# A change to a kernel

A Trainium2 kernel in Tile. Each change is traced through the code before it is run; then its result is given, and at the end why.

## The inputs

The reference program's inputs, by name, type and shape:

~~~text
x: float32 [64, 256, 320]
ctx_2048: float32 [64, 77, 512]
fside_S_0: float32 [256]
L0_xattn_Wq: float32 [320, 320]
L0_xattn_Wk: float32 [320, 512]
L0_xattn_Wv: float32 [320, 512]
L0_xattn_Wk_ip: float32 [320, 512]
L0_xattn_Wv_ip: float32 [320, 512]
L0_xattn_Wo: float32 [320, 320]
L0_xattn_bo: float32 [320]
L1_xattn_W_q: float32 [320, 320]
L1_xattn_W_k: float32 [512, 320]
L1_xattn_W_v: float32 [512, 320]
L1_xattn_W_k_ip: float32 [512, 320]
L1_xattn_W_v_ip: float32 [512, 320]
L1_xattn_W_out: float32 [320, 320]
L1_xattn_b_out: float32 [320]
~~~

## The kernel

This version passes the check below.

~~~python
from contextlib import ExitStack
import concourse.bass as bass
import concourse.tile as tile
from concourse import mybir
from concourse.masks import make_identity
from concourse._compat import with_exitstack
F32 = mybir.dt.float32
AF = mybir.ActivationFunctionType
ALU = mybir.AluOpType
AX = mybir.AxisListType
PSUM = bass.MemoryType.PSUM
H = 20
D = 16
C = 320
E = 512
S = 256
T = 77
NIP = 4
TT = T - NIP
P = 128
KE = E // P
PAD = 32
CP = H * PAD
CH = ((0, 128), (128, 128), (256, 64))
HALF = 64
CK = C + HALF
UNITS = ((0, 0), (0, 1), (1, 0), (1, 1), (2, 0))
SCALE = D**-0.5
SEM = 0.5
EPS = 1e-12
@with_exitstack
def tile_two_cross_attentions(ctx: ExitStack, tc: tile.TileContext, a: dict, out: bass.AP):
    nc = tc.nc
    x_in, c_in, cip_in = a["x"], a["ctx"], a["ctx_ip"]
    NB = x_in.shape[1] // S
    NP = NB // 2
    S2 = 2 * S
    const = ctx.enter_context(tc.tile_pool(name="const", bufs=1))
    big = ctx.enter_context(tc.tile_pool(name="big", bufs=2))
    xp = ctx.enter_context(tc.tile_pool(name="xp", bufs=3))
    ptp = ctx.enter_context(tc.tile_pool(name="ptp", bufs=6))
    sp = ctx.enter_context(tc.tile_pool(name="sp", bufs=4))
    small = ctx.enter_context(tc.tile_pool(name="small", bufs=4))
    psc = ctx.enter_context(tc.tile_pool(name="psc", bufs=2, space=PSUM))
    ptr = ctx.enter_context(tc.tile_pool(name="ptr", bufs=2, space=PSUM))
    pms = ctx.enter_context(tc.tile_pool(name="pms", bufs=2, space=PSUM))
    def load_chan(name):
        w = const.tile([P, 3, C], F32, tag=name, name=name)
        for i, (c0, n) in enumerate(CH):
            nc.sync.dma_start(w[:n, i, :], a[name][c0 : c0 + n, :])
        return w
    def load_ctx_weight(name, into=None):
        w = const.tile([P, KE, C], F32, tag=name, name=name) if into is None else into
        nc.sync.dma_start(w, a[name].rearrange("(k p) c -> p k c", p=P))
        return w
    def load_key_weight(name, into=None):
        w = const.tile([P, KE, CK], F32, tag=name, name=name) if into is None else into
        rows = a[name].rearrange("(k p) c -> p k c", p=P)
        nc.sync.dma_start(w[:, :, :C], rows)
        nc.sync.dma_start(w[:, :, C:], rows[:, :, C - HALF :])
        return w
    def load_out(name):
        w = const.tile([P, 3, C], F32, tag=name, name=name)
        for h in range(H):
            r = h % 8 * D
            nc.sync.dma_start(w[r : r + D, h // 8, :], a[name][h * PAD : h * PAD + D, :])
        return w
    def load_bias(name):
        w = const.tile([P, 3], F32, tag=name, name=name)
        for i, (c0, n) in enumerate(CH):
            nc.sync.dma_start(w[:n, i : i + 1], a[name][c0 : c0 + n, :])
        return w
    def load_pair(p):
        ct = big.tile([P, KE, 2, T], F32, tag="ct", name=f"ct{p}", bufs=3)
        nc.sync.dma_start(
            ct.rearrange("p k b t -> p k (b t)"),
            c_in[:, 2 * p * T : 2 * (p + 1) * T].rearrange("(k p) t -> p k t", p=P),
        )
        xt = xp.tile([P, 3, S2], F32, tag="x", name=f"x{p}")
        for i, (c0, n) in enumerate(CH):
            nc.sync.dma_start(xt[:n, i, :], x_in[c0 : c0 + n, p * S2 : (p + 1) * S2])
        return ct, xt
    wk, wv, wq, wo, bo = [None] * 2, [None] * 2, [None] * 2, [None] * 2, [None] * 2
    wk[0] = load_key_weight("wk0")
    loaded = {0: load_pair(0)}
    wq[0], wv[0] = load_chan("wq0"), load_ctx_weight("wv0")
    wo[0], bo[0] = load_out("wo0"), load_bias("bo0")
    stage = big.tile([P, 5 * S2], F32, tag="aT", name="stage")
    wkip = stage[:, : KE * CK].rearrange("p (k c) -> p k c", c=CK)
    cip = stage[:, KE * CK : KE * (CK + NIP * NB)].rearrange("p (k t) -> p k t", k=KE)
    load_key_weight("wkip1", wkip)
    nc.sync.dma_start(cip, cip_in.rearrange("(k p) t -> p k t", p=P))
    wk[1], wq[1], wv[1] = load_key_weight("wk1"), load_chan("wq1"), load_ctx_weight("wv1")
    wvip = load_ctx_weight("wvip1")
    wo[1], bo[1] = load_out("wo1"), load_bias("bo1")
    smask = const.tile([P, 2], F32, tag="smask", name="smask")
    nc.sync.dma_start(smask, a["smask"])
    ident = const.tile([P, P], F32, tag="ident", name="ident")
    make_identity(nc, ident)
    ones = const.tile([P, P], F32, tag="ones", name="ones")
    nc.vector.memset(ones, 1.0)
    def blocks(name, rows, n, width):
        m = const.tile([P, n], F32, tag=name, name=name)
        nc.gpsimd.memset(m, 1.0)
        nc.gpsimd.affine_select(
            out=m[:rows], in_=m[:rows], pattern=[[-width, n]], compare_op=ALU.is_ge,
            fill=0.0, base=0, channel_multiplier=1,
        )
        nc.gpsimd.affine_select(
            out=m[:rows], in_=m[:rows], pattern=[[width, n]], compare_op=ALU.is_ge,
            fill=0.0, base=width - 1, channel_multiplier=-1,
        )
        return m
    head_mask = blocks("head_mask", P, 8, D)
    nc.gpsimd.tensor_add(head_mask[:, :4], head_mask[:, :4], head_mask[:, 4:])
    ip_mask = blocks("ip_mask", H * NIP, H, NIP)
    vpad = [
        [const.tile([T, H // 2, 3, D], F32, tag=f"v{i}{b}", name=f"v{i}{b}") for b in range(2)] for i in range(2)
    ]
    vip_bd = [const.tile([H * NIP, C], F32, tag=f"vip{b}", name=f"vip{b}") for b in range(2)]
    for t in (*vpad[0], *vpad[1]):
        nc.vector.memset(t, 0.0)
    kipT = const.tile([P, 3, NIP * NB], F32, tag="kipT", name="kipT")
    rip = const.tile([P, NIP * NB], F32, tag="rip", name="rip")
    def image_tokens():
        for i in range(3):
            ps = pms.tile([P, 512], F32, tag="ms", name=f"kip_ps{i}")
            for k in range(KE):
                nc.tensor.matmul(
                    ps[:, : NIP * NB], wkip[:, k, i * P : (i + 1) * P], cip[:, k, :],
                    start=(k == 0), stop=(k == KE - 1),
                )
            nc.scalar.copy(kipT[:, i, :], ps[:, : NIP * NB])
        sq = big.tile([P, KE, NIP * NB], F32, tag="aT", name="cip_sq")
        nc.vector.tensor_mul(sq, cip, cip)
        ps = pms.tile([P, 512], F32, tag="ms", name="ss_ps")
        for k in range(KE):
            nc.tensor.matmul(ps[:, : NIP * NB], ones, sq[:, k, :], start=(k == 0), stop=(k == KE - 1))
        nc.vector.tensor_scalar_max(rip, ps[:, : NIP * NB], EPS * EPS)
        nc.scalar.activation(rip, rip, AF.Sqrt)
        nc.vector.reciprocal(rip, rip)
    def keys(l, p, ct):
        nt = (T, TT)[l]
        kT = big.tile([P, 3, 2, T], F32, tag=f"kT{l}", name=f"kT{l}_{p}")
        for i in range(3):
            ps = pms.tile([P, 512], F32, tag="ms", name=f"k_ps{l}_{p}_{i}")
            pv = ps[:, : 2 * nt].rearrange("p (b t) -> p b t", b=2)
            for k in range(KE):
                nc.tensor.matmul(
                    pv, wk[l][:, k, i * P : (i + 1) * P], ct[:, k, :, :nt],
                    start=(k == 0), stop=(k == KE - 1),
                )
            nc.scalar.copy(kT[:, i, :, :nt], pv)
        if l:
            nc.gpsimd.tensor_copy(
                kT[:, :, :, nt:],
                kipT[:, :, 2 * p * NIP : 2 * (p + 1) * NIP].rearrange("p i (b t) -> p i b t", b=2),
            )
        return kT
    def keys_by_head(l, p, b, kT):
        kbd = big.tile([P, 3, 4, T], F32, tag="kbd", name=f"kbd{l}_{p}_{b}", bufs=4)
        full = [P, 3, 4, T]
        nc.gpsimd.tensor_tensor(
            kbd,
            kT[:, :, b, :].unsqueeze(2).broadcast_to(full),
            head_mask[:, :4].unsqueeze(1).unsqueeze(3).broadcast_to(full),
            ALU.mult,
        )
        return kbd
    def values(l, p, b, ct):
        nt = (T, TT)[l]
        ps = pms.tile([P, 512], F32, tag="ms", name=f"v_ps{l}_{p}_{b}")
        for k in range(KE):
            nc.tensor.matmul(ps[:nt, :C], ct[:, k, b, :nt], wv[l][:, k, :], start=(k == 0), stop=(k == KE - 1))
        for e in range(2):
            nc.scalar.copy(
                vpad[l][b][:nt, :, 2 * e, :], ps[:nt, :C].rearrange("p (j e d) -> p j e d", e=2, d=D)[:, :, e, :]
            )
    def image_values(p, b, ct):
        n = H * NIP
        rep = small.tile([P, KE, H, NIP], F32, tag="rep", name=f"rep{p}_{b}", bufs=1)
        nc.gpsimd.tensor_copy(rep, ct[:, :, b, TT:].unsqueeze(2).broadcast_to([P, KE, H, NIP]))
        ps = pms.tile([P, 512], F32, tag="ms", name=f"vip_ps{p}_{b}")
        for k in range(KE):
            nc.tensor.matmul(
                ps[:n, :C], rep[:, k].rearrange("p h t -> p (h t)"), wvip[:, k, :],
                start=(k == 0), stop=(k == KE - 1),
            )
        nc.vector.tensor_mul(
            vip_bd[b].rearrange("p (h d) -> p h d", d=D),
            ps[:n, :C].rearrange("p (h d) -> p h d", d=D),
            ip_mask[:n].unsqueeze(2).broadcast_to([n, H, D]),
        )
    def gram(p, b, ct):
        ps = pms.tile([P, 512], F32, tag="ms", name=f"g_ps{p}_{b}")
        for k in range(KE):
            nc.tensor.matmul(ps[:TT, :T], ct[:, k, b, :TT], ct[:, k, b, :], start=(k == 0), stop=(k == KE - 1))
        g = small.tile([TT, T], F32, tag="gram", name=f"gram{p}_{b}", bufs=3)
        nc.vector.tensor_copy(g[:, :TT], ps[:TT, :TT])
        t0 = (2 * p + b) * NIP
        nc.vector.tensor_mul(g[:, TT:], ps[:TT, TT:T], rip[:TT, t0 : t0 + NIP])
        return g
    def queries(l, p, xt):
        qT = big.tile([P, 2, S2], F32, tag="q", name=f"q{l}_{p}")
        q2 = big.tile([P, 2, P], F32, tag="q2", name=f"q2{l}_{p}")
        for m in range(2):
            ps = pms.tile([P, 512], F32, tag="ms", name=f"q_ps{l}_{p}_{m}")
            for i, (_, kn) in enumerate(CH):
                nc.tensor.matmul(
                    ps, wq[l][:kn, i, m * P : (m + 1) * P], xt[:kn, i, :], start=(i == 0), stop=(i == 2)
                )
            nc.scalar.copy(qT[:, m, :], ps)
        ps = pms.tile([P, 512], F32, tag="ms", name=f"q_ps{l}_{p}_2")
        for i, (_, kn) in enumerate(CH):
            for s in range(2):
                nc.tensor.matmul(
                    ps[s * HALF : (s + 1) * HALF, :S].rearrange("p (b t) -> p b t", b=2),
                    wq[l][:kn, i, C - HALF :],
                    xt[:kn, i, :].rearrange("p (b s t) -> p b s t", b=2, s=2)[:, :, s, :],
                    start=(i == 0), stop=(i == 2),
                )
        nc.scalar.copy(q2.rearrange("p b t -> p (b t)"), ps[:, :S])
        return qT, q2
    def eight(t, b, u):
        part, s = UNITS[u]
        if part == 2:
            return t[:, b, :, 16:]
        return t[:, b, s, 8 * part : 8 * part + 8].rearrange("p (j g) ... -> p j g ...", j=2)
    def softmax(l, p, b, u, q, kbd, att):
        nt = (T, TT)[l]
        name = f"{l}_{p}_{b}{u}"
        part, s = UNITS[u]
        ps = psc.tile([P, 2, 512], F32, tag="sc", name=f"sc{name}")
        for j in range(2):
            r0, t0 = j * HALF, b * S + s * P
            rows = q[1][r0 : r0 + HALF, b, :] if part == 2 else q[0][r0 : r0 + HALF, part, t0 : t0 + P]
            nc.tensor.matmul(
                ps[:, j, : 4 * T], rows, kbd[r0 : r0 + HALF, part].rearrange("p g t -> p (g t)"),
                start=True, stop=True,
            )
        sc = ps[:, :, : 4 * T].rearrange("p j (g t) -> p j g t", t=T)
        mx = small.tile([P, 2, 4], F32, tag="mx", name=f"mx{name}")
        nc.vector.tensor_reduce(mx, sc[:, :, :, :nt], AX.X, ALU.max)
        w = sp.tile([P, 2, 4, T], F32, tag="w", name=f"w{name}")
        wt = w[:, :, :, :nt]
        full = [P, 2, 4, nt]
        nc.vector.tensor_tensor(wt, sc[:, :, :, :nt], mx.unsqueeze(3).broadcast_to(full), ALU.subtract)
        if l:
            nc.scalar.copy(eight(att, b, u), sc[:, :, :, nt:])
        nc.scalar.activation(wt, wt, AF.Exp, scale=SCALE)
        sm = small.tile([P, 2, 4], F32, tag="sm", name=f"sm{name}")
        nc.vector.tensor_reduce(sm, wt, AX.X, ALU.add)
        nc.vector.reciprocal(sm, sm)
        nc.gpsimd.tensor_tensor(wt, wt, sm.unsqueeze(3).broadcast_to(full), ALU.mult)
        return w
    def transposed(l, p, b, u, w, pts):
        nt = (T, TT)[l]
        part, s = UNITS[u]
        if part not in pts:
            pts[part] = ptp.tile([T, 8, S], F32, tag="pt", name=f"pt{l}_{p}_{b}_{part}")
        for j in range(2):
            ps = ptr.tile([P, 4, P], F32, tag="tr", name=f"tr{l}_{p}_{b}{u}_{j}")
            for i in range(4):
                nc.tensor.transpose(ps[:nt, i, :], w[:, j, i, :nt], ident)
            h0, at = (0, j) if part == 2 else (4 * j, s)
            nc.scalar.copy(pts[part][:nt, h0 : h0 + 4, at * P : (at + 1) * P], ps[:nt])
    def semantics(p, b, u, w, pts, g_sb, num, nrm):
        part, s = UNITS[u]
        ps = psc.tile([P, 2, 512], F32, tag="sc", name=f"sem{p}_{b}{u}")
        for j in range(2):
            for i in range(4):
                h, at = (i, j) if part == 2 else (4 * j + i, s)
                nc.tensor.matmul(
                    ps[:, j, i * T : (i + 1) * T], pts[part][:TT, h, at * P : (at + 1) * P], g_sb,
                    start=True, stop=True,
                )
        sm = ps[:, :, : 4 * T].rearrange("p j (g t) -> p j g t", t=T)
        nc.scalar.copy(eight(num, b, u), sm[:, :, :, TT:])
        prod = sp.tile([P, 2, 4, TT], F32, tag="prod", name=f"prod{p}_{b}{u}", bufs=1)
        nc.vector.tensor_tensor(prod, sm[:, :, :, :TT], w[:, :, :, :TT], ALU.mult)
        nc.vector.tensor_reduce(eight(nrm, b, u), prod, AX.X, ALU.add)
    def attend(l, p, b, part, pts, aT):
        nt, n = (T, TT)[l], CH[part][1]
        ps = pms.tile([P, 512], F32, tag="ms", name=f"pv{l}_{p}_{b}_{part}")
        for e in range(2):
            for j in range(n // PAD):
                nc.tensor.matmul(
                    ps[j * PAD : (j + 1) * PAD, :S],
                    vpad[l][b][:nt, 4 * part + j, e : e + 2, :].rearrange("p e d -> p (e d)"),
                    pts[part][:nt, 2 * j + e, :],
                    start=(e == 0), stop=(e == 1),
                )
        nc.scalar.copy(aT[:n, part, b * S : (b + 1) * S], ps[:n, :S])
    def image_weights(p, att, num, nrm):
        flat = "p b s h t -> p (b s h) t"
        r = nrm.rearrange("p b s h -> p (b s h)")
        nc.vector.tensor_scalar_max(r, r, EPS * EPS)
        nc.scalar.activation(r, r, AF.Sqrt)
        nc.vector.reciprocal(r, r)
        n3, a3 = num.rearrange(flat), att.rearrange(flat)
        full = [P, 4 * H, NIP]
        nc.vector.tensor_mul(n3, n3, r.unsqueeze(2).broadcast_to(full))
        nc.vector.scalar_tensor_tensor(n3, n3, SEM / SCALE, a3, ALU.mult, ALU.add)
        mx = small.tile([P, 4 * H], F32, tag="imx", name=f"imx{p}", bufs=2)
        nc.vector.tensor_reduce(mx, n3, AX.X, ALU.max)
        nc.vector.tensor_sub(n3, n3, mx.unsqueeze(2).broadcast_to(full))
        nc.scalar.activation(n3, n3, AF.Exp, scale=SCALE)
        nc.vector.tensor_reduce(mx, n3, AX.X, ALU.add)
        nc.vector.reciprocal(mx, mx)
        m4 = mx.rearrange("p (b s h) -> p b s h", b=2, s=2)
        nc.vector.tensor_mul(m4, m4, smask.unsqueeze(1).unsqueeze(3).broadcast_to([P, 2, 2, H]))
        nc.vector.tensor_mul(n3, n3, mx.unsqueeze(2).broadcast_to(full))
    def image_transposed(p, num):
        n = H * NIP
        ps = ptr.tile([P, 4, P], F32, tag="tr", name=f"itr{p}")
        for b in range(2):
            for s in range(2):
                nc.tensor.transpose(ps[:n, 2 * b + s, :], num[:, b, s].rearrange("p h t -> p (h t)"), ident)
        wT = big.tile([n, S2], F32, tag="iwT", name=f"iwT{p}", bufs=1)
        nc.scalar.copy(wT, ps[:n].rearrange("p j t -> p (j t)"))
        return wT
    def image_attend(p, wT, aT):
        for i, (c0, n) in enumerate(CH):
            ps = pms.tile([P, 512], F32, tag="ms", name=f"ipv{p}_{i}")
            for b in range(2):
                nc.tensor.matmul(
                    ps[:n, b * S : (b + 1) * S], vip_bd[b][:, c0 : c0 + n],
                    wT[:, b * S : (b + 1) * S], start=True, stop=True,
                )
            nc.vector.tensor_add(aT[:n, i, :], ps[:n], aT[:n, i, :])
    def project(l, p, aT, xt):
        for m, (c0, n) in enumerate(CH):
            ps = pms.tile([P, 512], F32, tag="ms", name=f"o_ps{l}_{p}_{m}")
            for k, (_, kn) in enumerate(CH):
                nc.tensor.matmul(ps[:n], wo[l][:kn, k, c0 : c0 + n], aT[:kn, k, :], start=(k == 0), stop=(k == 2))
            nc.vector.scalar_tensor_tensor(
                xt[:n, m, :], ps[:n], bo[l][:n, m : m + 1], xt[:n, m, :], ALU.add, ALU.add
            )
    def layer(l, p):
        ct, xt = loaded[p]
        kT = keys(l, p, ct)
        kbd = [keys_by_head(l, p, 0, kT), None]
        yield
        for b in range(2):
            values(l, p, b, ct)
        att = num = nrm = g_sb = None
        if l:
            for b in range(2):
                image_values(p, b, ct)
            g_sb = [gram(p, b, ct) for b in range(2)]
            att = small.tile([P, 2, 2, H, NIP], F32, tag="att", name=f"att{p}", bufs=2)
            num = small.tile([P, 2, 2, H, NIP], F32, tag="num", name=f"num{p}", bufs=2)
            nrm = small.tile([P, 2, 2, H], F32, tag="nrm", name=f"nrm{p}", bufs=2)
        yield
        q = queries(l, p, xt)
        aT = big.tile([P, 3, S2], F32, tag="aT", name=f"aT{l}_{p}")
        yield
        pts = [{}, {}]
        def after(b, u, w):
            part, s = UNITS[u]
            if l:
                semantics(p, b, u, w, pts[b], g_sb[b], num, nrm)
            if s or part == 2:
                attend(l, p, b, part, pts[b], aT)
        last = None
        for b in range(2):
            for u in range(len(UNITS)):
                w = softmax(l, p, b, u, q, kbd[b], att)
                if (b, u) == (0, 3):
                    kbd[1] = keys_by_head(l, p, 1, kT)
                if last:
                    transposed(l, p, *last, pts[last[0]])
                yield
                if last:
                    after(*last)
                last = (b, u, w)
                yield
        transposed(l, p, *last, pts[last[0]])
        yield
        after(*last)
        yield
        if l:
            image_weights(p, att, num, nrm)
            yield
            wT = image_transposed(p, num)
            yield
            image_attend(p, wT, aT)
            yield
        project(l, p, aT, xt)
        if l:
            for i, (c0, n) in enumerate(CH):
                nc.sync.dma_start(out[c0 : c0 + n, p * S2 : (p + 1) * S2], xt[:n, i, :])
            del loaded[p]
    image_tokens()
    for p in range(NP + 1):
        if p + 1 < NP:
            loaded[p + 1] = load_pair(p + 1)
        running = [layer(l, q) for l, q in ((0, p), (1, p - 1)) if 0 <= q < NP]
        while running:
            running = [g for g in running if next(g, True) is None]
def kernel(**inputs):
    import numpy as np
    import concourse.bacc as bacc
    from concourse.bass_utils import run_bass_kernel_spmd
    given = {k: np.asarray(v) for k, v in inputs.items()}
    nb = given["x"].shape[0]
    ctx_rows = given["ctx_2048"].reshape(nb * T, E)
    ip_rows = given["ctx_2048"][:, TT:, :].reshape(nb * NIP, E)
    def padded(w):
        rows = np.zeros((H, PAD, C), w.dtype)
        rows[:, :D] = w.reshape(H, D, C)
        return rows.reshape(CP, C)
    laid = {
        "x": given["x"].reshape(nb * S, C).T,
        "ctx": ctx_rows.T,
        "ctx_ip": ip_rows.T,
        "smask": given["fside_S_0"].reshape(S // P, P).T,
        "wq0": given["L0_xattn_Wq"].T,
        "wk0": given["L0_xattn_Wk"].T,
        "wv0": given["L0_xattn_Wv"].T,
        "wo0": padded(given["L0_xattn_Wo"].T),
        "bo0": given["L0_xattn_bo"].reshape(C, 1),
        "wq1": given["L1_xattn_W_q"],
        "wk1": given["L1_xattn_W_k"],
        "wv1": given["L1_xattn_W_v"],
        "wkip1": given["L1_xattn_W_k_ip"],
        "wvip1": given["L1_xattn_W_v_ip"],
        "wo1": padded(given["L1_xattn_W_out"]),
        "bo1": given["L1_xattn_b_out"].reshape(C, 1),
    }
    nc = bacc.Bacc("TRN2", target_bir_lowering=False, num_devices=1)
    arrays, aps = {}, {}
    for name, v in laid.items():
        v = np.ascontiguousarray(v)
        arrays[f"in_{name}_dram"] = v
        aps[name] = nc.dram_tensor(
            f"in_{name}_dram", v.shape, mybir.dt.from_np(v.dtype), kind="ExternalInput"
        ).ap()
    out = nc.dram_tensor("out_0_dram", (C, nb * S), F32, kind="ExternalOutput").ap()
    with tile.TileContext(nc) as tc:
        tile_two_cross_attentions(tc, aps, out)
    r = run_bass_kernel_spmd(nc, [arrays], core_ids=[0])
    got = r.results[0]["out_0_dram"]
    return np.ascontiguousarray(got.T).reshape(nb, S, C)
~~~

## The check

Each version is built for the chip and then run in the instruction-level simulator with its race detector on. The run must end, and the outputs must be finite and agree with the reference within bounds. A version can fail by a data race, a semaphore race, a deadlock, NaN or inf, wrong values, a read of memory that it has not written, or a refusal by the build. The simulator fills memory that was never written with NaN and refuses most reads of bytes that still belong to an earlier tile. Tile gives a tile its slot at its first write; tiles of one tag take their slots in the order in which the code first writes them, while other ready work may be reordered; a deadlock over slots is found when the kernel is built.

## Change 1, to the kernel above

~~~diff
--- before.py
+++ after.py
@@ -21,10 +21,13 @@
 KE = E // P
 PAD = 32
 CP = H * PAD
-CH = ((0, 128), (128, 128), (256, 64))
 HALF = 64
+CH = (0, 128, 192)
 CK = C + HALF
+GV = T + D + 1
 UNITS = ((0, 0), (0, 1), (1, 0), (1, 1), (2, 0))
+NU = 2 * len(UNITS)
+LAG = NU + 3
 SCALE = D**-0.5
 SEM = 0.5
 EPS = 1e-12
@@ -37,17 +40,24 @@
     S2 = 2 * S
     const = ctx.enter_context(tc.tile_pool(name="const", bufs=1))
     big = ctx.enter_context(tc.tile_pool(name="big", bufs=2))
-    xp = ctx.enter_context(tc.tile_pool(name="xp", bufs=3))
-    ptp = ctx.enter_context(tc.tile_pool(name="ptp", bufs=6))
-    sp = ctx.enter_context(tc.tile_pool(name="sp", bufs=4))
+    sp = ctx.enter_context(tc.tile_pool(name="sp", bufs=2))
     small = ctx.enter_context(tc.tile_pool(name="small", bufs=4))
     psc = ctx.enter_context(tc.tile_pool(name="psc", bufs=2, space=PSUM))
+    dram = ctx.enter_context(tc.tile_pool(name="dram", bufs=1, space=bass.MemoryType.DRAM))
     ptr = ctx.enter_context(tc.tile_pool(name="ptr", bufs=2, space=PSUM))
     pms = ctx.enter_context(tc.tile_pool(name="pms", bufs=2, space=PSUM))
     def load_chan(name):
         w = const.tile([P, 3, C], F32, tag=name, name=name)
-        for i, (c0, n) in enumerate(CH):
-            nc.sync.dma_start(w[:n, i, :], a[name][c0 : c0 + n, :])
+        nc.vector.memset(w[:HALF, 2, :], 0.0)
+        nc.sync.dma_start(w[:, :2, :], a[name][: 2 * P, :].rearrange("(i p) c -> p i c", p=P))
+        nc.sync.dma_start(w[HALF:, 2, :], a[name][2 * P :, :])
+        return w
+    def load_out(name):
+        w = const.tile([P, 3, C], F32, tag=name, name=name)
+        nc.vector.memset(w[:HALF, 2, :], 0.0)
+        for h in range(H):
+            r = h % 8 * D + HALF * (h >= 16)
+            nc.sync.dma_start(w[r : r + D, h // 8, :], a[name][h * PAD : h * PAD + D, :])
         return w
     def load_ctx_weight(name, into=None):
         w = const.tile([P, KE, C], F32, tag=name, name=name) if into is None else into
@@ -59,39 +69,36 @@
         nc.sync.dma_start(w[:, :, :C], rows)
         nc.sync.dma_start(w[:, :, C:], rows[:, :, C - HALF :])
         return w
-    def load_out(name):
-        w = const.tile([P, 3, C], F32, tag=name, name=name)
-        for h in range(H):
-            r = h % 8 * D
-            nc.sync.dma_start(w[r : r + D, h // 8, :], a[name][h * PAD : h * PAD + D, :])
-        return w
     def load_bias(name):
         w = const.tile([P, 3], F32, tag=name, name=name)
-        for i, (c0, n) in enumerate(CH):
-            nc.sync.dma_start(w[:n, i : i + 1], a[name][c0 : c0 + n, :])
+        for i, c0 in enumerate(CH):
+            nc.sync.dma_start(w[:, i : i + 1], a[name][c0 : c0 + P, :])
         return w
-    def load_pair(p):
-        ct = big.tile([P, KE, 2, T], F32, tag="ct", name=f"ct{p}", bufs=3)
+    cts, xts = {}, {}
+    def load_context(p):
+        ct = cts[p] = big.tile([P, KE, 2, T], F32, tag="ct", name=f"ct{p}", bufs=3)
         nc.sync.dma_start(
             ct.rearrange("p k b t -> p k (b t)"),
             c_in[:, 2 * p * T : 2 * (p + 1) * T].rearrange("(k p) t -> p k t", p=P),
         )
-        xt = xp.tile([P, 3, S2], F32, tag="x", name=f"x{p}")
-        for i, (c0, n) in enumerate(CH):
-            nc.sync.dma_start(xt[:n, i, :], x_in[c0 : c0 + n, p * S2 : (p + 1) * S2])
-        return ct, xt
+    def load_x(p):
+        xt = xts[p] = big.tile([P, 3, S2], F32, tag="x", name=f"x{p}", bufs=3)
+        for i, c0 in enumerate(CH):
+            nc.sync.dma_start(xt[:, i, :], x_in[c0 : c0 + P, p * S2 : (p + 1) * S2])
     wk, wv, wq, wo, bo = [None] * 2, [None] * 2, [None] * 2, [None] * 2, [None] * 2
     wk[0] = load_key_weight("wk0")
-    loaded = {0: load_pair(0)}
+    load_context(0)
+    load_x(0)
     wq[0], wv[0] = load_chan("wq0"), load_ctx_weight("wv0")
-    wo[0], bo[0] = load_out("wo0"), load_bias("bo0")
-    stage = big.tile([P, 5 * S2], F32, tag="aT", name="stage")
-    wkip = stage[:, : KE * CK].rearrange("p (k c) -> p k c", c=CK)
-    cip = stage[:, KE * CK : KE * (CK + NIP * NB)].rearrange("p (k t) -> p k t", k=KE)
+    wkip = big.tile([P, KE, CK], F32, tag="x", name="wkip", bufs=3)
+    wvip = big.tile([P, KE, C], F32, tag="x", name="wvip", bufs=3)
+    cip = big.tile([P, KE, NIP * NB], F32, tag="q1", name="cip")
+    wk[1], wv[1] = load_key_weight("wk1"), load_ctx_weight("wv1")
+    load_ctx_weight("wvip1", wvip)
     load_key_weight("wkip1", wkip)
     nc.sync.dma_start(cip, cip_in.rearrange("(k p) t -> p k t", p=P))
-    wk[1], wq[1], wv[1] = load_key_weight("wk1"), load_chan("wq1"), load_ctx_weight("wv1")
-    wvip = load_ctx_weight("wvip1")
+    wo[0], bo[0] = load_out("wo0"), load_bias("bo0")
+    wq[1] = load_chan("wq1")
     wo[1], bo[1] = load_out("wo1"), load_bias("bo1")
     smask = const.tile([P, 2], F32, tag="smask", name="smask")
     nc.sync.dma_start(smask, a["smask"])
@@ -114,12 +121,12 @@
     head_mask = blocks("head_mask", P, 8, D)
     nc.gpsimd.tensor_add(head_mask[:, :4], head_mask[:, :4], head_mask[:, 4:])
     ip_mask = blocks("ip_mask", H * NIP, H, NIP)
-    vpad = [
-        [const.tile([T, H // 2, 3, D], F32, tag=f"v{i}{b}", name=f"v{i}{b}") for b in range(2)] for i in range(2)
-    ]
-    vip_bd = [const.tile([H * NIP, C], F32, tag=f"vip{b}", name=f"vip{b}") for b in range(2)]
-    for t in (*vpad[0], *vpad[1]):
-        nc.vector.memset(t, 0.0)
+    vpad = [const.tile([T, H // 2, 3, D], F32, tag=f"v{b}", name=f"v{b}") for b in range(2)]
+    gv = [const.tile([TT, H, GV], F32, tag=f"gv{b}", name=f"gv{b}") for b in range(2)]
+    for b in range(2):
+        nc.vector.memset(vpad[b], 0.0)
+        nc.vector.memset(gv[b][:, :, GV - 1 :], 1.0)
+    vip_rows = dram.tile([NIP * NB, C], F32, tag="vip_rows", name="vip_rows")
     kipT = const.tile([P, 3, NIP * NB], F32, tag="kipT", name="kipT")
     rip = const.tile([P, NIP * NB], F32, tag="rip", name="rip")
     def image_tokens():
@@ -131,7 +138,17 @@
                     start=(k == 0), stop=(k == KE - 1),
                 )
             nc.scalar.copy(kipT[:, i, :], ps[:, : NIP * NB])
-        sq = big.tile([P, KE, NIP * NB], F32, tag="aT", name="cip_sq")
+        for r0 in range(0, NIP * NB, P):
+            n = min(P, NIP * NB - r0)
+            ps = pms.tile([P, 512], F32, tag="ms", name=f"vip_ps{r0}")
+            for k in range(KE):
+                nc.tensor.matmul(
+                    ps[:n, :C], cip[:, k, r0 : r0 + n], wvip[:, k, :], start=(k == 0), stop=(k == KE - 1)
+                )
+            rows = small.tile([P, C], F32, tag="num", name=f"vip_rows{r0}", bufs=2)
+            nc.scalar.copy(rows[:n], ps[:n, :C])
+            nc.sync.dma_start(vip_rows[r0 : r0 + n, :], rows[:n])
+        sq = wkip.rearrange("p k c -> p (k c)")[:, : KE * NIP * NB].rearrange("p (k t) -> p k t", k=KE)
         nc.vector.tensor_mul(sq, cip, cip)
         ps = pms.tile([P, 512], F32, tag="ms", name="ss_ps")
         for k in range(KE):
@@ -139,97 +156,120 @@
         nc.vector.tensor_scalar_max(rip, ps[:, : NIP * NB], EPS * EPS)
         nc.scalar.activation(rip, rip, AF.Sqrt)
         nc.vector.reciprocal(rip, rip)
-    def keys(l, p, ct):
+    kTs, kbds, qs, vips, aTs = {}, {}, {}, {}, {}
+    def keys(l, p, i):
         nt = (T, TT)[l]
-        kT = big.tile([P, 3, 2, T], F32, tag=f"kT{l}", name=f"kT{l}_{p}")
-        for i in range(3):
-            ps = pms.tile([P, 512], F32, tag="ms", name=f"k_ps{l}_{p}_{i}")
-            pv = ps[:, : 2 * nt].rearrange("p (b t) -> p b t", b=2)
-            for k in range(KE):
-                nc.tensor.matmul(
-                    pv, wk[l][:, k, i * P : (i + 1) * P], ct[:, k, :, :nt],
-                    start=(k == 0), stop=(k == KE - 1),
-                )
-            nc.scalar.copy(kT[:, i, :, :nt], pv)
+        if i == 0:
+            kTs[l] = big.tile([P, 3, 2, T], F32, tag=f"kT{l}", name=f"kT{l}_{p}", bufs=1)
+        kT = kTs[l]
+        ps = pms.tile([P, 512], F32, tag="ms", name=f"k_ps{l}_{p}_{i}")
+        pv = ps[:, : 2 * nt].rearrange("p (b t) -> p b t", b=2)
+        for k in range(KE):
+            nc.tensor.matmul(
+                pv, wk[l][:, k, i * P : (i + 1) * P], cts[p][:, k, :, :nt], start=(k == 0), stop=(k == KE - 1)
+            )
+        nc.scalar.copy(kT[:, i, :, :nt], pv)
+        if i < 2:
+            return
         if l:
             nc.gpsimd.tensor_copy(
                 kT[:, :, :, nt:],
                 kipT[:, :, 2 * p * NIP : 2 * (p + 1) * NIP].rearrange("p i (b t) -> p i b t", b=2),
             )
-        return kT
-    def keys_by_head(l, p, b, kT):
-        kbd = big.tile([P, 3, 4, T], F32, tag="kbd", name=f"kbd{l}_{p}_{b}", bufs=4)
+    def keys_by_head(l, p, b):
+        kbd = kbds[l, b] = big.tile([P, 3, 4, T], F32, tag=f"kbd{l}", name=f"kbd{l}_{p}_{b}")
         full = [P, 3, 4, T]
         nc.gpsimd.tensor_tensor(
             kbd,
-            kT[:, :, b, :].unsqueeze(2).broadcast_to(full),
+            kTs[l][:, :, b, :].unsqueeze(2).broadcast_to(full),
             head_mask[:, :4].unsqueeze(1).unsqueeze(3).broadcast_to(full),
             ALU.mult,
         )
-        return kbd
-    def values(l, p, b, ct):
+    def values(l, p, b):
         nt = (T, TT)[l]
         ps = pms.tile([P, 512], F32, tag="ms", name=f"v_ps{l}_{p}_{b}")
         for k in range(KE):
-            nc.tensor.matmul(ps[:nt, :C], ct[:, k, b, :nt], wv[l][:, k, :], start=(k == 0), stop=(k == KE - 1))
+            nc.tensor.matmul(
+                ps[:nt, :C], cts[p][:, k, b, :nt], wv[l][:, k, :], start=(k == 0), stop=(k == KE - 1)
+            )
+        if l:
+            nc.scalar.copy(
+                gv[b][:, :, T : T + D], ps[:nt, :C].rearrange("p (h d) -> p h d", d=D)
+            )
+            return
+        v = ps[:nt, :C].rearrange("p (j e d) -> p j e d", e=2, d=D)
         for e in range(2):
-            nc.scalar.copy(
-                vpad[l][b][:nt, :, 2 * e, :], ps[:nt, :C].rearrange("p (j e d) -> p j e d", e=2, d=D)[:, :, e, :]
-            )
-    def image_values(p, b, ct):
-        n = H * NIP
-        rep = small.tile([P, KE, H, NIP], F32, tag="rep", name=f"rep{p}_{b}", bufs=1)
-        nc.gpsimd.tensor_copy(rep, ct[:, :, b, TT:].unsqueeze(2).broadcast_to([P, KE, H, NIP]))
-        ps = pms.tile([P, 512], F32, tag="ms", name=f"vip_ps{p}_{b}")
-        for k in range(KE):
-            nc.tensor.matmul(
-                ps[:n, :C], rep[:, k].rearrange("p h t -> p (h t)"), wvip[:, k, :],
-                start=(k == 0), stop=(k == KE - 1),
-            )
-        nc.vector.tensor_mul(
-            vip_bd[b].rearrange("p (h d) -> p h d", d=D),
-            ps[:n, :C].rearrange("p (h d) -> p h d", d=D),
-            ip_mask[:n].unsqueeze(2).broadcast_to([n, H, D]),
-        )
-    def gram(p, b, ct):
+            nc.scalar.copy(vpad[b][:nt, :, 2 * e, :], v[:, :, e, :])
+    def image_values(p, b):
+        n, r0 = H * NIP, (2 * p + b) * NIP
+        vip = vips[p, b] = big.tile([n, C], F32, tag="vip", name=f"vip{p}_{b}", bufs=3)
+        for h in range(H):
+            nc.sync.dma_start(vip[h * NIP : (h + 1) * NIP, :], vip_rows[r0 : r0 + NIP, :])
+        v = vip.rearrange("p (h d) -> p h d", d=D)
+        nc.gpsimd.tensor_tensor(v, v, ip_mask[:n].unsqueeze(2).broadcast_to([n, H, D]), ALU.mult)
+    def gram(p, b):
+        ct = cts[p]
         ps = pms.tile([P, 512], F32, tag="ms", name=f"g_ps{p}_{b}")
         for k in range(KE):
             nc.tensor.matmul(ps[:TT, :T], ct[:, k, b, :TT], ct[:, k, b, :], start=(k == 0), stop=(k == KE - 1))
-        g = small.tile([TT, T], F32, tag="gram", name=f"gram{p}_{b}", bufs=3)
+        g = small.tile([TT, T], F32, tag="gram", name=f"gram{p}_{b}", bufs=2)
         nc.vector.tensor_copy(g[:, :TT], ps[:TT, :TT])
         t0 = (2 * p + b) * NIP
         nc.vector.tensor_mul(g[:, TT:], ps[:TT, TT:T], rip[:TT, t0 : t0 + NIP])
-        return g
-    def queries(l, p, xt):
-        qT = big.tile([P, 2, S2], F32, tag="q", name=f"q{l}_{p}")
-        q2 = big.tile([P, 2, P], F32, tag="q2", name=f"q2{l}_{p}")
-        for m in range(2):
-            ps = pms.tile([P, 512], F32, tag="ms", name=f"q_ps{l}_{p}_{m}")
-            for i, (_, kn) in enumerate(CH):
+        nc.gpsimd.tensor_copy(gv[b][:, :, :T], g.unsqueeze(1).broadcast_to([TT, H, T]))
+    def queries(l, p, m):
+        xt = xts[p]
+        ps = pms.tile([P, 512], F32, tag="ms", name=f"q_ps{l}_{p}_{m}")
+        if m < 2:
+            if m == 0:
+                qs[l, p] = (
+                    big.tile([P, 2, S2], F32, tag=f"q{l}", name=f"q{l}_{p}"),
+                    big.tile([P, 2, P], F32, tag=f"qs{l}", name=f"qs{l}_{p}"),
+                )
+            for i in range(3):
                 nc.tensor.matmul(
-                    ps, wq[l][:kn, i, m * P : (m + 1) * P], xt[:kn, i, :], start=(i == 0), stop=(i == 2)
+                    ps, wq[l][:, i, m * P : (m + 1) * P], xt[:, i, :], start=(i == 0), stop=(i == 2)
                 )
-            nc.scalar.copy(qT[:, m, :], ps)
-        ps = pms.tile([P, 512], F32, tag="ms", name=f"q_ps{l}_{p}_2")
-        for i, (_, kn) in enumerate(CH):
+            nc.scalar.copy(qs[l, p][0][:, m, :], ps)
+            return
+        for i in range(3):
             for s in range(2):
                 nc.tensor.matmul(
                     ps[s * HALF : (s + 1) * HALF, :S].rearrange("p (b t) -> p b t", b=2),
-                    wq[l][:kn, i, C - HALF :],
-                    xt[:kn, i, :].rearrange("p (b s t) -> p b s t", b=2, s=2)[:, :, s, :],
+                    wq[l][:, i, C - HALF :],
+                    xt[:, i, :].rearrange("p (b s t) -> p b s t", b=2, s=2)[:, :, s, :],
                     start=(i == 0), stop=(i == 2),
                 )
-        nc.scalar.copy(q2.rearrange("p b t -> p (b t)"), ps[:, :S])
-        return qT, q2
+        nc.scalar.copy(qs[l, p][1].rearrange("p b t -> p (b t)"), ps[:, :S])
+    def project(l, p, m):
+        aT, xt = aTs[l, p], xts[p]
+        ps = pms.tile([P, 512], F32, tag="ms", name=f"o_ps{l}_{p}_{m}")
+        for k in range(3):
+            nc.tensor.matmul(ps, wo[l][:, k, CH[m] : CH[m] + P], aT[:, k, :], start=(k == 0), stop=(k == 2))
+        nc.vector.scalar_tensor_tensor(
+            xt[:, m, :], ps, bo[l][:, m : m + 1], xt[:, m, :], ALU.add, ALU.add
+        )
+        if l:
+            r0, c0 = (HALF, 2 * P) if m == 2 else (0, CH[m])
+            nc.sync.dma_start(out[c0 : c0 + P - r0, p * S2 : (p + 1) * S2], xt[r0:, m, :])
     def eight(t, b, u):
         part, s = UNITS[u]
         if part == 2:
             return t[:, b, :, 16:]
         return t[:, b, s, 8 * part : 8 * part + 8].rearrange("p (j g) ... -> p j g ...", j=2)
-    def softmax(l, p, b, u, q, kbd, att):
+    stats = {}
+    ws, pts = {}, {}
+    def scores(l, p, b, u):
         nt = (T, TT)[l]
         name = f"{l}_{p}_{b}{u}"
         part, s = UNITS[u]
+        q, kbd = qs[l, p], kbds[l, b]
+        if l and (b, u) == (0, 0):
+            stats[p] = (
+                small.tile([P, 2, 2, H, NIP], F32, tag="att", name=f"att{p}", bufs=2),
+                big.tile([P, 2, 2, H, NIP + D + 1], F32, tag="sums", name=f"sums{p}", bufs=2),
+                small.tile([P, 2, 2, H], F32, tag="nrm", name=f"nrm{p}", bufs=2),
+            )
         ps = psc.tile([P, 2, 512], F32, tag="sc", name=f"sc{name}")
         for j in range(2):
             r0, t0 = j * HALF, b * S + s * P
@@ -241,65 +281,110 @@
         sc = ps[:, :, : 4 * T].rearrange("p j (g t) -> p j g t", t=T)
         mx = small.tile([P, 2, 4], F32, tag="mx", name=f"mx{name}")
         nc.vector.tensor_reduce(mx, sc[:, :, :, :nt], AX.X, ALU.max)
-        w = sp.tile([P, 2, 4, T], F32, tag="w", name=f"w{name}")
-        wt = w[:, :, :, :nt]
-        full = [P, 2, 4, nt]
-        nc.vector.tensor_tensor(wt, sc[:, :, :, :nt], mx.unsqueeze(3).broadcast_to(full), ALU.subtract)
+        w = ws[l] = sp.tile([P, 2, 4, T], F32, tag=f"w{l}", name=f"w{name}")
+        nc.vector.tensor_tensor(
+            w[:, :, :, :nt], sc[:, :, :, :nt], mx.unsqueeze(3).broadcast_to([P, 2, 4, nt]), ALU.subtract
+        )
         if l:
-            nc.scalar.copy(eight(att, b, u), sc[:, :, :, nt:])
+            nc.scalar.copy(eight(stats[p][0], b, u), sc[:, :, :, nt:])
+    def exponential(l):
+        wt = ws[l][:, :, :, : (T, TT)[l]]
         nc.scalar.activation(wt, wt, AF.Exp, scale=SCALE)
-        sm = small.tile([P, 2, 4], F32, tag="sm", name=f"sm{name}")
-        nc.vector.tensor_reduce(sm, wt, AX.X, ALU.add)
+    def normalize(g):
+        w = ws[0]
+        sm = small.tile([P, 2, 4], F32, tag="sm", name=f"sm{g}")
+        nc.vector.tensor_reduce(sm, w, AX.X, ALU.add)
         nc.vector.reciprocal(sm, sm)
-        nc.gpsimd.tensor_tensor(wt, wt, sm.unsqueeze(3).broadcast_to(full), ALU.mult)
-        return w
-    def transposed(l, p, b, u, w, pts):
+        nc.gpsimd.tensor_tensor(w, w, sm.unsqueeze(3).broadcast_to([P, 2, 4, T]), ALU.mult)
+    def transposed(l, p, b, u, w):
         nt = (T, TT)[l]
         part, s = UNITS[u]
-        if part not in pts:
-            pts[part] = ptp.tile([T, 8, S], F32, tag="pt", name=f"pt{l}_{p}_{b}_{part}")
+        if l:
+            pt = pts[l] = sp.tile([TT, 8, P], F32, tag="pt1", name=f"pt1_{p}_{b}_{u}")
         for j in range(2):
             ps = ptr.tile([P, 4, P], F32, tag="tr", name=f"tr{l}_{p}_{b}{u}_{j}")
             for i in range(4):
                 nc.tensor.transpose(ps[:nt, i, :], w[:, j, i, :nt], ident)
-            h0, at = (0, j) if part == 2 else (4 * j, s)
-            nc.scalar.copy(pts[part][:nt, h0 : h0 + 4, at * P : (at + 1) * P], ps[:nt])
-    def semantics(p, b, u, w, pts, g_sb, num, nrm):
-        part, s = UNITS[u]
+            if l:
+                to = pt[:, 4 * j : 4 * j + 4, :]
+            else:
+                four, at = (4, j) if part == 2 else (2 * part + j, s)
+                if at == 0:
+                    pts[0, four] = sp.tile([T, 4, S], F32, tag="pt0", name=f"pt0_{p}_{b}_{four}", bufs=4)
+                to = pts[0, four][:, :, at * P : (at + 1) * P]
+            nc.scalar.copy(to, ps[:nt])
+    def semantics(p, b, u, w):
+        _, sums, nrm = stats[p]
         ps = psc.tile([P, 2, 512], F32, tag="sc", name=f"sem{p}_{b}{u}")
+        part, _ = UNITS[u]
         for j in range(2):
             for i in range(4):
-                h, at = (i, j) if part == 2 else (4 * j + i, s)
+                h = 16 + i if part == 2 else 8 * part + 4 * j + i
                 nc.tensor.matmul(
-                    ps[:, j, i * T : (i + 1) * T], pts[part][:TT, h, at * P : (at + 1) * P], g_sb,
+                    ps[:, j, i * GV : (i + 1) * GV], pts[1][:, 4 * j + i, :], gv[b][:, h, :],
                     start=True, stop=True,
                 )
-        sm = ps[:, :, : 4 * T].rearrange("p j (g t) -> p j g t", t=T)
-        nc.scalar.copy(eight(num, b, u), sm[:, :, :, TT:])
+        sm = ps[:, :, : 4 * GV].rearrange("p j (g t) -> p j g t", t=GV)
+        nc.scalar.copy(eight(sums, b, u), sm[:, :, :, TT:])
         prod = sp.tile([P, 2, 4, TT], F32, tag="prod", name=f"prod{p}_{b}{u}", bufs=1)
         nc.vector.tensor_tensor(prod, sm[:, :, :, :TT], w[:, :, :, :TT], ALU.mult)
         nc.vector.tensor_reduce(eight(nrm, b, u), prod, AX.X, ALU.add)
-    def attend(l, p, b, part, pts, aT):
-        nt, n = (T, TT)[l], CH[part][1]
-        ps = pms.tile([P, 512], F32, tag="ms", name=f"pv{l}_{p}_{b}_{part}")
-        for e in range(2):
-            for j in range(n // PAD):
-                nc.tensor.matmul(
-                    ps[j * PAD : (j + 1) * PAD, :S],
-                    vpad[l][b][:nt, 4 * part + j, e : e + 2, :].rearrange("p e d -> p (e d)"),
-                    pts[part][:nt, 2 * j + e, :],
-                    start=(e == 0), stop=(e == 1),
-                )
-        nc.scalar.copy(aT[:n, part, b * S : (b + 1) * S], ps[:n, :S])
-    def image_weights(p, att, num, nrm):
-        flat = "p b s h t -> p (b s h) t"
-        r = nrm.rearrange("p b s h -> p (b s h)")
+    def attend(p, b, parts):
+        if (0, p) not in aTs:
+            aTs[0, p] = big.tile([P, 3, S2], F32, tag="aT0", name=f"aT0_{p}", bufs=1)
+        ps = pms.tile([P, 512], F32, tag="ms", name=f"pv{p}_{b}_{parts[0]}")
+        for n, i in enumerate(parts):
+            for e in range(2):
+                for j in range(4):
+                    pair = CH[i] // PAD + j
+                    nc.tensor.matmul(
+                        ps[j * PAD : (j + 1) * PAD, n * S : (n + 1) * S],
+                        vpad[b][:, pair, e : e + 2, :].rearrange("p e d -> p (e d)"),
+                        pts[0, pair // 2][:, pair % 2 * 2 + e, :],
+                        start=(e == 0), stop=(e == 1),
+                    )
+        n = len(parts)
+        nc.scalar.copy(
+            aTs[0, p][:, parts[0] : parts[0] + n, b * S : (b + 1) * S],
+            ps[:, : n * S].rearrange("p (n t) -> p n t", n=n),
+        )
+    recs = {}
+    def text_output(p, b):
+        sums = stats[p][1]
+        if b == 0:
+            recs[p] = small.tile([P, 2, 2, H], F32, tag="rec", name=f"rec{p}", bufs=2)
+            aTs[1, p] = big.tile([P, 3, S2], F32, tag="aT1", name=f"aT1_{p}", bufs=1)
+        rec = recs[p]
+        nc.vector.reciprocal(rec[:, b], sums[:, b, :, :, NIP + D])
+        an = big.tile([P, 2, H, D], F32, tag="an", name=f"an{p}_{b}", bufs=1)
+        for s in range(2):
+            nc.gpsimd.tensor_tensor(
+                an[:, s], sums[:, b, s, :, NIP : NIP + D],
+                rec[:, b, s].unsqueeze(2).broadcast_to([P, H, D]), ALU.mult,
+            )
+        return an
+    def text_transposed(p, b, an):
+        for s in range(2):
+            ps = ptr.tile([P, 4, P], F32, tag="tr", name=f"atr{p}_{b}{s}")
+            for i in range(3):
+                nc.tensor.transpose(ps[:, i, :], an[:, s].rearrange("p h d -> p (h d)")[:, CH[i] : CH[i] + P], ident)
+            t0 = b * S + s * P
+            nc.scalar.copy(aTs[1, p][:, :, t0 : t0 + P], ps[:, :3])
+    def image_weights(p):
+        att, sums, nrm = stats[p]
+        flat = "p b s h -> p (b s h)"
+        num = small.tile([P, 2, 2, H, NIP], F32, tag="num", name=f"num{p}", bufs=2)
+        n3 = num.rearrange("p b s h t -> p (b s h) t")
+        s3, a3 = (t.rearrange("p b s h t -> p (b s h) t") for t in (sums, att))
+        r, rec = nrm.rearrange(flat), recs[p].rearrange(flat)
+        nc.vector.tensor_mul(r, r, rec)
+        nc.vector.tensor_mul(r, r, rec)
         nc.vector.tensor_scalar_max(r, r, EPS * EPS)
         nc.scalar.activation(r, r, AF.Sqrt)
         nc.vector.reciprocal(r, r)
-        n3, a3 = num.rearrange(flat), att.rearrange(flat)
+        nc.vector.tensor_mul(r, r, rec)
         full = [P, 4 * H, NIP]
-        nc.vector.tensor_mul(n3, n3, r.unsqueeze(2).broadcast_to(full))
+        nc.vector.tensor_mul(n3, s3[:, :, :NIP], r.unsqueeze(2).broadcast_to(full))
         nc.vector.scalar_tensor_tensor(n3, n3, SEM / SCALE, a3, ALU.mult, ALU.add)
         mx = small.tile([P, 4 * H], F32, tag="imx", name=f"imx{p}", bufs=2)
         nc.vector.tensor_reduce(mx, n3, AX.X, ALU.max)
@@ -310,6 +395,7 @@
         m4 = mx.rearrange("p (b s h) -> p b s h", b=2, s=2)
         nc.vector.tensor_mul(m4, m4, smask.unsqueeze(1).unsqueeze(3).broadcast_to([P, 2, 2, H]))
         nc.vector.tensor_mul(n3, n3, mx.unsqueeze(2).broadcast_to(full))
+        return num
     def image_transposed(p, num):
         n = H * NIP
         ps = ptr.tile([P, 4, P], F32, tag="tr", name=f"itr{p}")
@@ -319,85 +405,118 @@
         wT = big.tile([n, S2], F32, tag="iwT", name=f"iwT{p}", bufs=1)
         nc.scalar.copy(wT, ps[:n].rearrange("p j t -> p (j t)"))
         return wT
-    def image_attend(p, wT, aT):
-        for i, (c0, n) in enumerate(CH):
-            ps = pms.tile([P, 512], F32, tag="ms", name=f"ipv{p}_{i}")
+    def image_attend(p, wT, i):
+        ps = pms.tile([P, 512], F32, tag="ms", name=f"ipv{p}_{i}")
+        for b in range(2):
+            nc.tensor.matmul(
+                ps[:, b * S : (b + 1) * S], vips[p, b][:, CH[i] : CH[i] + P],
+                wT[:, b * S : (b + 1) * S], start=True, stop=True,
+            )
+        aT = aTs[1, p]
+        nc.vector.tensor_add(aT[:, i, :], ps, aT[:, i, :])
+    made = {}
+    def fillers(k, p):
+        f = ([], [])
+        def add(half, q, fn, *args):
+            if 0 <= q < NP:
+                f[half].append((fn, args))
+        if k == 0:
+            add(0, p - 1, project, 0, p - 1, 0)
+            add(1, p - 1, project, 0, p - 1, 1)
+        elif k == 1:
+            add(0, p - 1, project, 0, p - 1, 2)
+            add(1, p - 1, queries, 1, p - 1, 0)
+            add(1, p, keys_by_head, 0, p, 1)
+        elif k == 2:
+            add(0, p - 1, queries, 1, p - 1, 1)
+            add(0, p, values, 0, p, 1)
+            add(1, p - 1, queries, 1, p - 1, 2)
+        elif k == 3:
+            add(0, p + 1, keys, 0, p + 1, 0)
+            add(0, p + 1, keys, 0, p + 1, 1)
+            add(1, p + 1, keys, 0, p + 1, 2)
+        elif k == 4:
+            add(0, p - 1, keys_by_head, 1, p - 1, 1)
+            add(0, p - 1, gram, p - 1, 1)
+            add(0, p - 1, values, 1, p - 1, 1)
+            add(1, p - 2, lambda: made.update(wT=image_transposed(p - 2, made["num"])))
+            for i in range(3):
+                add(1, p - 2, lambda i=i: image_attend(p - 2, made["wT"], i))
+        elif k == 5:
+            add(0, p - 2, project, 1, p - 2, 0)
+            add(1, p - 2, project, 1, p - 2, 1)
+        elif k == 6:
+            add(0, p - 2, project, 1, p - 2, 2)
+            add(1, p + 1, load_x, p + 1)
+            add(1, p + 1, keys_by_head, 0, p + 1, 0)
+            add(1, p + 1, values, 0, p + 1, 0)
+        elif k == 7:
+            for i in range(3):
+                add(i > 0, p, keys, 1, p, i)
             for b in range(2):
-                nc.tensor.matmul(
-                    ps[:n, b * S : (b + 1) * S], vip_bd[b][:, c0 : c0 + n],
-                    wT[:, b * S : (b + 1) * S], start=True, stop=True,
-                )
-            nc.vector.tensor_add(aT[:n, i, :], ps[:n], aT[:n, i, :])
-    def project(l, p, aT, xt):
-        for m, (c0, n) in enumerate(CH):
-            ps = pms.tile([P, 512], F32, tag="ms", name=f"o_ps{l}_{p}_{m}")
-            for k, (_, kn) in enumerate(CH):
-                nc.tensor.matmul(ps[:n], wo[l][:kn, k, c0 : c0 + n], aT[:kn, k, :], start=(k == 0), stop=(k == 2))
-            nc.vector.scalar_tensor_tensor(
-                xt[:n, m, :], ps[:n], bo[l][:n, m : m + 1], xt[:n, m, :], ALU.add, ALU.add
-            )
-    def layer(l, p):
-        ct, xt = loaded[p]
-        kT = keys(l, p, ct)
-        kbd = [keys_by_head(l, p, 0, kT), None]
-        yield
-        for b in range(2):
-            values(l, p, b, ct)
-        att = num = nrm = g_sb = None
-        if l:
-            for b in range(2):
-                image_values(p, b, ct)
-            g_sb = [gram(p, b, ct) for b in range(2)]
-            att = small.tile([P, 2, 2, H, NIP], F32, tag="att", name=f"att{p}", bufs=2)
-            num = small.tile([P, 2, 2, H, NIP], F32, tag="num", name=f"num{p}", bufs=2)
-            nrm = small.tile([P, 2, 2, H], F32, tag="nrm", name=f"nrm{p}", bufs=2)
-        yield
-        q = queries(l, p, xt)
-        aT = big.tile([P, 3, S2], F32, tag="aT", name=f"aT{l}_{p}")
-        yield
-        pts = [{}, {}]
-        def after(b, u, w):
-            part, s = UNITS[u]
-            if l:
-                semantics(p, b, u, w, pts[b], g_sb[b], num, nrm)
-            if s or part == 2:
-                attend(l, p, b, part, pts[b], aT)
-        last = None
-        for b in range(2):
-            for u in range(len(UNITS)):
-                w = softmax(l, p, b, u, q, kbd[b], att)
-                if (b, u) == (0, 3):
-                    kbd[1] = keys_by_head(l, p, 1, kT)
-                if last:
-                    transposed(l, p, *last, pts[last[0]])
-                yield
-                if last:
-                    after(*last)
-                last = (b, u, w)
-                yield
-        transposed(l, p, *last, pts[last[0]])
-        yield
-        after(*last)
-        yield
-        if l:
-            image_weights(p, att, num, nrm)
-            yield
-            wT = image_transposed(p, num)
-            yield
-            image_attend(p, wT, aT)
-            yield
-        project(l, p, aT, xt)
-        if l:
-            for i, (c0, n) in enumerate(CH):
-                nc.sync.dma_start(out[c0 : c0 + n, p * S2 : (p + 1) * S2], xt[:n, i, :])
-            del loaded[p]
+                add(1, p, image_values, p, b)
+        elif k == 8:
+            add(0, p + 1, queries, 0, p + 1, 0)
+            add(1, p, keys_by_head, 1, p, 0)
+            add(1, p + 1, queries, 0, p + 1, 2)
+        else:
+            add(0, p + 1, queries, 0, p + 1, 1)
+            add(1, p, gram, p, 0)
+            add(1, p, values, 1, p, 0)
+        return f
+    def unit(g):
+        return (g // NU, g % NU // len(UNITS), g % len(UNITS)) if 0 <= g < NP * NU else None
+    for i in range(3):
+        keys(0, 0, i)
+    keys_by_head(0, 0, 0)
+    values(0, 0, 0)
+    for m in range(3):
+        queries(0, 0, m)
     image_tokens()
-    for p in range(NP + 1):
-        if p + 1 < NP:
-            loaded[p + 1] = load_pair(p + 1)
-        running = [layer(l, q) for l, q in ((0, p), (1, p - 1)) if 0 <= q < NP]
-        while running:
-            running = [g for g in running if next(g, True) is None]
+    an = []
+    last0 = last1 = None
+    for g in range(NP * NU + LAG + 4):
+        p, k = divmod(g, NU)
+        if k == 0 and p + 1 < NP:
+            load_context(p + 1)
+        first, second = fillers(k, p)
+        now0, now1 = unit(g), unit(g - LAG)
+        if now0:
+            scores(0, *now0)
+        if now1:
+            scores(1, *now1)
+        if last1:
+            transposed(1, *last1)
+        if now0:
+            exponential(0)
+        for fn, args in first:
+            fn(*args)
+        if last0:
+            transposed(0, *last0)
+        if now1:
+            exponential(1)
+        if now0:
+            normalize(g)
+        for args in an:
+            text_transposed(*args)
+        an = []
+        if last1:
+            q, b, u, w = last1
+            semantics(q, b, u, w)
+            if u == len(UNITS) - 1:
+                an.append((q, b, text_output(q, b)))
+                if b:
+                    made["num"] = image_weights(q)
+        if last0:
+            q, b, u, _ = last0
+            if u == 1:
+                attend(q, b, (0,))
+            elif u == len(UNITS) - 1:
+                attend(q, b, (1, 2))
+        for fn, args in second:
+            fn(*args)
+        last0 = (*now0, ws[0]) if now0 else None
+        last1 = (*now1, ws[1]) if now1 else None
 def kernel(**inputs):
     import numpy as np
     import concourse.bacc as bacc
~~~

### Trace

1. Hunks in order.
   - `CH` becomes starts `(0, 128, 192)`; `GV = 94`, `NU = 10`, `LAG = 13`.
   - Pools: `xp` and `ptp` go; a DRAM pool comes.
   - `load_chan` and `load_out` zero rows 0-63 of chunk 2. Bias and x chunks are 128 rows each.
   - `wkip` and `wvip` share tag `x`; `cip` uses tag `q1`.
   - `gv[b]` holds gram (77), values (16) and a ones column. `vip_rows` is a DRAM scratch.
   - Keys, queries, projections and others become per-piece functions with dicts.
   - New tags: `aT0`, `aT1` and `kT*` (1 buffer), `kbd0/1`, `w0/1`, `pt1`, `pt0` (4), `sums`, `an`, `vip` (3).
   - The layer generators become one loop over `g`, with `fillers(k, p)` in two halves.

2. Do the overlapping chunks count channels 192-255 twice? Chunk 2 of `wq` and `wo` has zeros in rows 0-63. `load_out` puts head 16 at `r = 0 + 64`, chunk 2, and chunk 2 of `aT` starts at channel 192, so row 64 is channel 256 = 16·16. `project` with m = 2 updates all 128 rows of x, and the store uses `xt[64:]` into out rows 256-319. The sums are right.

3. PSUM. `semantics` writes 4·94 = 376 columns of a 512-column bank. `attend(p, b, (1, 2))` puts two 256-column groups in one bank. All e = 0 and e = 1 matmuls of n = 0 are issued before n = 1 starts. The Trainium skill says a `first_mm` clears bits and not data, so the finished n = 0 sums stay. Banks: 2·2 + 2 + 2 = 8.

4. Space, per partition.
   - const is about 58.0 KB plus 64·NB.
   - big is 99,040 B (x 18,432; q0 and q1 16,384; kbd 14,848; sums 13,440; aT0 and aT1 12,288; ct 7,392; the rest smaller).
   - sp is 36,768 B and small about 7.9 KB.
   - The total is near 201.6 KB plus 64·NB, against about 212,800 B. For NB = 64 the margin is about 7 KB, so it fits.

5. Normalisation of layer 1. The text weights are now unnormalised; the ones column gives the sum at index `NIP + D` of `sums` (73 + 20 = 93). `image_weights` multiplies `r` by `rec` twice before the root and once after the reciprocal. That equals the old formula.

6. Slots of `pt0` (4 buffers, five tiles per b). Unit 0 makes fours 0 and 1, unit 2 makes 2 and 3, unit 4 makes 4. `attend(q, b, (0,))` at u = 1 is the last reader of 0 and 1, ahead of tile 4 in the code. `(1, 2)` at u = 4 reads 2, 3, 4 before the next b writes more than one of them. Closed by the call order.

7. Slots of `vip` (3 buffers). `vips[p, *]` are written at g = 10p+7 and read by `image_attend(p, ...)` at 10p+24. `vips[p+1, 1]` at 10p+17 is the fourth live tile and must wait for that read. Does it block `load_context(p+3)` at 10p+20, whose keys come at 10p+23, ahead of the image product? Other ready work may be scheduled past a tile that has no slot, and nothing before the image product depends on `vips[p+1, 1]`. No cycle is shown.

8. `gv[0]` is rewritten at 10p+9; its readers for pair p run at 10p+14 to 10p+18, and the next write is at 10p+19. `gv[1]` is written at 10p+14 and read at 10p+19 to 10p+23; the next write is at 10p+24. `kbd` tiles: `(0,p+1,0)` at 10p+6 follows its predecessor's last scores at 10p+4. These hold.

9. `aT0` is next: who writes all of it before `project(0, ...)` reads? The writers are `attend(q, b, (0,))` at u == 1 and `attend(q, b, (1, 2))` at u == 4, run for `last0`. For pair 0:
   - g = 2: last0 = (0,0,1) writes chunk 0, columns 0-255.
   - g = 5: last0 = (0,0,4) writes chunks 1 and 2, columns 0-255.
   - g = 7: last0 = (0,1,1) writes chunk 0, columns 256-511.
   - g = 10: last0 = (0,1,4) writes chunks 1 and 2, columns 256-511.

   At g = 10, `divmod(10, 10)` gives p = 1, k = 0. There `add(0, p - 1, project, 0, p - 1, 0)` puts `project(0, 0, 0)` in half 0.

10. Order within one trip of the loop: scores, `transposed(1, ...)`, `exponential(0)`, then `for fn, args in first: fn(*args)`, then `transposed(0, *last0)`, and only much later `attend(q, b, (1, 2))`, then `second`. So at g = 10 the projection's matmuls `aT[:, k, :]` for k = 1, 2 over all 512 columns are traced before the attend that writes `aTs[0, 0][:, 1:3, 256:512]`. The `transposed` of unit 4, which that attend needs, also comes after.

11. Could Tile's dependency tracking repair this? It orders accesses by the order in which the code makes them. The attend's later copy becomes a write after the projection's read, so it waits for the read. Does an earlier tile leave legal data there? `aT0` is first allocated for pair 0 with one buffer, and nothing memsets it; `stage` with the old tag is gone. Those bytes were never written, for any NB with at least one pair.

12. What follows: the simulator's NaN fill in columns 256-511 of chunks 1 and 2 enters `project(0, 0, 0)`, and from there x chunk 0 of pair 0 and layer 1's queries. m = 1 is in the second half and m = 2 comes at k = 1, so both follow the attend; only m = 0 is early.

13. Layer 1's counterpart: `an` of b = 1 is made at 10p+23 and transposed at 10p+24 ahead of the second half, where `image_attend` runs, and `project(1, ...)` is at 10p+25. That order is sound. `vip_rows` is written in `image_tokens` before its reads at k = 7.

14. Weighing: the one certain fault is the first-half projection at k = 0, ahead of the last attend of its pair. It occurs on every schedule, since program order fixes the dependency direction. Forecast: a read of never-written `aT0` bytes, with NaN as its consequence if that is what is reported. The vip slot wait is only a remote second risk.

Verdict before the run: it reads memory that it has not written, or goes out of bounds (chance of passing: 4 in 100).

### Result

The version read memory that it had not written, or went out of bounds.

~~~text
RuntimeError: Attempt to read data for sbuf tensor aT0_0_354 (id: 51) accessed memory that's partially uninitialized
~~~

## Trying a fix

Steps 9 to 12 found this: `aT0_0_354` in the message is the tile named `aT0_0`. At g = 10 `project(0, 0, 0)` reads columns 256-511 of its chunks 1 and 2 in the first half, before `attend(0, 1, (1, 2))` writes them. The projection must follow that attend.

~~~diff
--- before.py
+++ after.py
@@ -422,5 +422,5 @@
                 f[half].append((fn, args))
         if k == 0:
-            add(0, p - 1, project, 0, p - 1, 0)
+            add(1, p - 1, project, 0, p - 1, 0)
             add(1, p - 1, project, 0, p - 1, 1)
         elif k == 1:
~~~

The second half runs after the last attend, so all of `aT0` is written before any of the three projections. Piece 2 still comes at k = 1, before `queries(1, ...)` there and before the next pair's first `aT0` write at k = 2. No space is added; two `ms` tiles simply follow one another. What remains is a fault that the early stop hid, such as a wrong value in layer 1. Chance of passing: 85 in 100.

The patched version passed the check.

The pass confirms that the misplaced piece was the fault that stopped the check, and no second fault shows. It does not confirm behaviour on a chip, where the patched version was not run. The patch cures the fault by moving a single call and adds no needless wait. It gives up only the place of `project(0, p - 1, 0)` in the first half of k = 0; the rest of the change stays, and the check shows no other place that needs mending.

## Why change 1 failed

The deciding rule is Tile's: it takes dependencies from the order in which the code makes the accesses, so a later attend cannot feed an earlier read. In the old kernel `project` followed the last `after(*last)` of its layer, which protected the order.

A chip would be harmed: the matmul would sum leftover SBUF bytes into x chunk 0 (not run).

The trace in hindsight. The forecast was right. Steps 9 to 11 decided it: the four attend trips, the place of `first` in the loop, and the dependency direction. Recounting confirms them, and the byte sums of step 4.

Step 12 does not hold where it says that the NaN fill "enters `project(0, 0, 0)`": the simulator refused the read, so nothing entered x. Step 14 kept both readings open, and the message settles it as a refused read. Step 1 wrongly lists `kT*` among the new tags: the old kernel already had `kT0` and `kT1`, with two buffers each, and only the count changed.

Step 7 leaned on a scheduler freedom. The patched version keeps the same three-slot `vip` tag and call places, and passes, so that doubt is closed for the build and simulator.

To carry over. When a kernel is rescheduled into filler slots, check in the order of the code, within a loop trip and across trips, that a reader comes after every call that writes the values it is meant to read, over the full column range it reads.
